# Reordering the folded-weight units so the bias-fold unit runs before the last weight-fold units, with matching changes to its row buffer, the PE/ACT interleave and the store to DRAM

A Trainium2 kernel in raw Bass, reviewed for correctness before it was run.

## The reference

~~~python
import numpy as np
import jax
import jax.numpy as jnp
def _softmax(x, axis=-1):
    return jax.nn.softmax(x, axis=axis)
def _gelu(x):
    return jax.nn.gelu(x, approximate=True)
def _silu(x):
    return jax.nn.silu(x)
def _sigmoid(x):
    return jax.nn.sigmoid(x)
def _layernorm(x, axis=-1, eps=1e-05):
    m = jnp.mean(x, axis=axis, keepdims=True)
    v = jnp.var(x, axis=axis, keepdims=True)
    return (x - m) / jnp.sqrt(v + eps)
def _scatter_add(tgt, idx, src, axis=0):
    return tgt.at[idx].add(src)
def _segment_sum(src, seg, n):
    return jax.ops.segment_sum(src, seg, n)
kernel_name = 'mk_gnn_resnorm_d4_gnn_r8_5e785b'
def setup_inputs(seed: int=0):
    np.random.seed(seed)
    _w = jnp.asarray
    def _rec_inputs():
        import jax
        import jax.numpy as jnp
        _gk = jax.random.key(seed)
        x = -0.0002928 + 1 * jax.random.normal(jax.random.fold_in(_gk, 1), (1024, 512), jnp.float32)
        src = jax.random.randint(jax.random.fold_in(_gk, 2), (32768,), 0, 1024, jnp.int32)
        dst = jnp.minimum((1024 * jax.random.uniform(jax.random.fold_in(_gk, 3), (32768,)) ** 2.0).astype(jnp.int32), 8191)
        _o = jnp.argsort(dst, stable=True)
        src = src[_o]
        dst = dst[_o]
        return (x, src, dst)
    x, src, dst = _rec_inputs()
    def _L0_gnn_setup():
        import jax, jax.numpy as jnp
        import numpy as np
        N_NODES = 1024
        N_EDGES = 32768
        D_IN = 512
        D_OUT = 512
        key = jax.random.key(seed)
        k1, k2, k3 = jax.random.split(key, 3)
        x = jax.random.normal(k1, (N_NODES, D_IN), dtype=jnp.float32)
        edge_index = jax.random.randint(k2, (2, N_EDGES), 0, N_NODES, dtype=jnp.int64)
        weight = jax.random.normal(k3, (D_IN, D_OUT), dtype=jnp.float32)
        bias = jnp.zeros((D_OUT,), dtype=jnp.float32)
        return {'x': x, 'edge_index': edge_index, 'weight': weight, 'bias': bias}
    _L0_gnn_all = _L0_gnn_setup()
    _L0_gnn_in = {k: v for k, v in _L0_gnn_all.items() if k in ('weight', 'bias')}
    del _L0_gnn_all
    def _L1_gnn_setup():
        import jax, jax.numpy as jnp
        import numpy as np
        N_NODES = 1250
        N_EDGES = 20000
        D_IN = 512
        D_HID = 512
        D_OUT = 512
        def _gcn_norm(edge_index, n_nodes):
            loop = jnp.arange(n_nodes, dtype=edge_index.dtype)
            src = jnp.concatenate([edge_index[0], loop])
            dst = jnp.concatenate([edge_index[1], loop])
            deg = jax.ops.segment_sum(jnp.ones_like(dst, dtype=jnp.float32), dst, num_segments=n_nodes)
            dinv = jnp.where(deg > 0, jax.lax.rsqrt(jnp.maximum(deg, 1.0)), 0.0)
            norm = dinv[src] * dinv[dst]
            return (src, dst, norm)
        def _gcn_conv(x, W, b, src, dst, norm, n_nodes):
            xw = x @ W
            msg = xw[src] * norm[:, None]
            out = jax.ops.segment_sum(msg, dst, num_segments=n_nodes)
            return out + b
        key = jax.random.key(seed)
        ks = jax.random.split(key, 8)
        x = jax.random.normal(ks[0], (N_NODES, D_IN), dtype=jnp.float32)
        edge_index = jax.random.randint(ks[1], (2, N_EDGES), 0, N_NODES, dtype=jnp.int64)
        def glorot(k, fan_in, fan_out):
            s = jnp.sqrt(6.0 / (fan_in + fan_out))
            return jax.random.uniform(k, (fan_in, fan_out), dtype=jnp.float32, minval=-s, maxval=s)
        W1 = glorot(ks[2], D_IN, D_HID)
        W2 = glorot(ks[3], D_HID, D_OUT)
        W3 = glorot(ks[4], D_OUT, D_OUT)
        b1 = jnp.zeros((D_HID,), jnp.float32)
        b2 = jnp.zeros((D_OUT,), jnp.float32)
        b3 = jnp.zeros((D_OUT,), jnp.float32)
        return {'x': x, 'edge_index': edge_index, 'W1': W1, 'b1': b1, 'W2': W2, 'b2': b2, 'W3': W3, 'b3': b3}
    _L1_gnn_all = _L1_gnn_setup()
    _L1_gnn_in = {k: v for k, v in _L1_gnn_all.items() if k in ('W1', 'b1', 'W2', 'b2', 'W3', 'b3')}
    del _L1_gnn_all
    def _L2_gnn_setup():
        import jax, jax.numpy as jnp
        import numpy as np
        NEG = -1000000.0
        key = jax.random.key(seed)
        ks = jax.random.split(key, 8)
        N, D_IN, D_Q, D_K, E = (1024, 512, 512, 512, 32768)
        s = 1.0 / np.sqrt(D_IN)
        return {'x': jax.random.normal(ks[0], (N, D_IN), dtype=jnp.float32), 'edge_index': jax.random.randint(ks[1], (2, E), 0, N, dtype=jnp.int64), 'Wq': jax.random.normal(ks[2], (D_IN, D_Q), dtype=jnp.float32) * s, 'bq': jax.random.normal(ks[3], (D_Q,), dtype=jnp.float32) * 0.01, 'Wk': jax.random.normal(ks[4], (D_IN, D_K), dtype=jnp.float32) * s, 'bk': jax.random.normal(ks[5], (D_K,), dtype=jnp.float32) * 0.01, 'Wv': jax.random.normal(ks[6], (D_IN, D_K), dtype=jnp.float32) * s, 'bv': jax.random.normal(ks[7], (D_K,), dtype=jnp.float32) * 0.01}
    _L2_gnn_all = _L2_gnn_setup()
    _L2_gnn_in = {k: v for k, v in _L2_gnn_all.items() if k in ('Wq', 'bq', 'Wk', 'bk', 'Wv', 'bv')}
    del _L2_gnn_all
    def _L3_gnn_setup():
        import jax, jax.numpy as jnp
        import numpy as np
        N_NODES = 1250
        def gcn_conv(x, edge_index, W, b):
            n = x.shape[0]
            h = x @ W
            loop = jnp.arange(n, dtype=edge_index.dtype)
            src = jnp.concatenate([edge_index[0], loop])
            dst = jnp.concatenate([edge_index[1], loop])
            ones = jnp.ones(src.shape[0], dtype=h.dtype)
            deg = jax.ops.segment_sum(ones, dst, num_segments=n)
            dis = jnp.where(deg > 0, jax.lax.rsqrt(deg), 0.0)
            norm = dis[src] * dis[dst]
            msg = h[src] * norm[:, None]
            out = jax.ops.segment_sum(msg, dst, num_segments=n)
            return out + b
        key = jax.random.key(seed)
        k1, k2, k3, k4, k5 = jax.random.split(key, 5)
        num_features, hidden, num_classes = (512, 512, 512)
        x = jax.random.normal(k1, (N_NODES, num_features), dtype=jnp.float32)
        edge_index = jax.random.randint(k2, (2, 20000), 0, N_NODES, dtype=jnp.int64)
        s1 = 1.0 / np.sqrt(num_features)
        s2 = 1.0 / np.sqrt(hidden)
        W1 = jax.random.uniform(k3, (num_features, hidden), jnp.float32, -s1, s1)
        b1 = jnp.zeros((hidden,), jnp.float32)
        W2 = jax.random.uniform(k4, (hidden, num_classes), jnp.float32, -s2, s2)
        b2 = jnp.zeros((num_classes,), jnp.float32)
        return {'x': x, 'edge_index': edge_index, 'W1': W1, 'b1': b1, 'W2': W2, 'b2': b2}
    _L3_gnn_all = _L3_gnn_setup()
    _L3_gnn_in = {k: v for k, v in _L3_gnn_all.items() if k in ('W1', 'b1', 'W2', 'b2')}
    del _L3_gnn_all
    return {'x': x, 'src': src, 'dst': dst, 'L0_gnn_weight': _L0_gnn_in['weight'], 'L0_gnn_bias': _L0_gnn_in['bias'], 'L1_gnn_W1': _L1_gnn_in['W1'], 'L1_gnn_b1': _L1_gnn_in['b1'], 'L1_gnn_W2': _L1_gnn_in['W2'], 'L1_gnn_b2': _L1_gnn_in['b2'], 'L1_gnn_W3': _L1_gnn_in['W3'], 'L1_gnn_b3': _L1_gnn_in['b3'], 'L2_gnn_Wq': _L2_gnn_in['Wq'], 'L2_gnn_bq': _L2_gnn_in['bq'], 'L2_gnn_Wk': _L2_gnn_in['Wk'], 'L2_gnn_bk': _L2_gnn_in['bk'], 'L2_gnn_Wv': _L2_gnn_in['Wv'], 'L2_gnn_bv': _L2_gnn_in['bv'], 'L3_gnn_W1': _L3_gnn_in['W1'], 'L3_gnn_b1': _L3_gnn_in['b1'], 'L3_gnn_W2': _L3_gnn_in['W2'], 'L3_gnn_b2': _L3_gnn_in['b2']}
def reference(x, src, dst, L0_gnn_weight, L0_gnn_bias, L1_gnn_W1, L1_gnn_b1, L1_gnn_W2, L1_gnn_b2, L1_gnn_W3, L1_gnn_b3, L2_gnn_Wq, L2_gnn_bq, L2_gnn_Wk, L2_gnn_bk, L2_gnn_Wv, L2_gnn_bv, L3_gnn_W1, L3_gnn_b1, L3_gnn_W2, L3_gnn_b2):
    import jax
    import jax.numpy as jnp
    def _L0_gnn_ref(x, edge_index, weight, bias):
        import jax, jax.numpy as jnp
        import numpy as np
        N_NODES = 1024
        N_EDGES = 32768
        D_IN = 512
        D_OUT = 512
        n = x.shape[0]
        adj = jnp.zeros((n, n), dtype=x.dtype)
        adj = adj.at[edge_index[0], edge_index[1]].set(1.0)
        adj = adj.at[edge_index[1], edge_index[0]].set(1.0)
        adj = adj + jnp.eye(n, dtype=x.dtype)
        deg = jnp.sum(adj, axis=1)
        dinv = 1.0 / jnp.sqrt(deg)
        adj = adj * dinv[:, None] * dinv[None, :]
        return adj @ (x @ weight) + bias
    def _L1_gnn_ref(x, edge_index, W1, b1, W2, b2, W3, b3):
        import jax, jax.numpy as jnp
        import numpy as np
        N_NODES = 1250
        N_EDGES = 20000
        D_IN = 512
        D_HID = 512
        D_OUT = 512
        def _gcn_norm(edge_index, n_nodes):
            loop = jnp.arange(n_nodes, dtype=edge_index.dtype)
            src = jnp.concatenate([edge_index[0], loop])
            dst = jnp.concatenate([edge_index[1], loop])
            deg = jax.ops.segment_sum(jnp.ones_like(dst, dtype=jnp.float32), dst, num_segments=n_nodes)
            dinv = jnp.where(deg > 0, jax.lax.rsqrt(jnp.maximum(deg, 1.0)), 0.0)
            norm = dinv[src] * dinv[dst]
            return (src, dst, norm)
        def _gcn_conv(x, W, b, src, dst, norm, n_nodes):
            xw = x @ W
            msg = xw[src] * norm[:, None]
            out = jax.ops.segment_sum(msg, dst, num_segments=n_nodes)
            return out + b
        n = x.shape[0]
        src, dst, norm = _gcn_norm(edge_index, n)
        h = _gcn_conv(x, W1, b1, src, dst, norm, n)
        h = _gcn_conv(h, W2, b2, src, dst, norm, n)
        h = _gcn_conv(h, W3, b3, src, dst, norm, n)
        return h
    def _L2_gnn_ref(x, edge_index, Wq, bq, Wk, bk, Wv, bv):
        import jax, jax.numpy as jnp
        import numpy as np
        NEG = -1000000.0
        q = x @ Wq + bq
        k = x @ Wk + bk
        v = x @ Wv + bv
        N = x.shape[0]
        adj = jnp.zeros((N, N), dtype=x.dtype).at[edge_index[0], edge_index[1]].set(1.0)
        a = q @ k.T / jnp.sqrt(jnp.asarray(q.shape[-1], dtype=x.dtype))
        a = a * adj + (1.0 - adj) * NEG
        attn = jax.nn.softmax(a, axis=-1)
        return attn @ v
    def _L3_gnn_ref(x, edge_index, W1, b1, W2, b2):
        import jax, jax.numpy as jnp
        import numpy as np
        N_NODES = 1250
        def gcn_conv(x, edge_index, W, b):
            n = x.shape[0]
            h = x @ W
            loop = jnp.arange(n, dtype=edge_index.dtype)
            src = jnp.concatenate([edge_index[0], loop])
            dst = jnp.concatenate([edge_index[1], loop])
            ones = jnp.ones(src.shape[0], dtype=h.dtype)
            deg = jax.ops.segment_sum(ones, dst, num_segments=n)
            dis = jnp.where(deg > 0, jax.lax.rsqrt(deg), 0.0)
            norm = dis[src] * dis[dst]
            msg = h[src] * norm[:, None]
            out = jax.ops.segment_sum(msg, dst, num_segments=n)
            return out + b
        h = jax.nn.relu(gcn_conv(x, edge_index, W1, b1))
        out = gcn_conv(h, edge_index, W2, b2)
        return out
    edge_index = jnp.stack([src, dst])
    x = _layernorm(x + _L0_gnn_ref(x, edge_index, L0_gnn_weight, L0_gnn_bias), axis=-1)
    x = _layernorm(x + _L1_gnn_ref(x, edge_index, L1_gnn_W1, L1_gnn_b1, L1_gnn_W2, L1_gnn_b2, L1_gnn_W3, L1_gnn_b3), axis=-1)
    x = _layernorm(x + _L2_gnn_ref(x, edge_index, L2_gnn_Wq, L2_gnn_bq, L2_gnn_Wk, L2_gnn_bk, L2_gnn_Wv, L2_gnn_bv), axis=-1)
    x = _layernorm(x + _L3_gnn_ref(x, edge_index, L3_gnn_W1, L3_gnn_b1, L3_gnn_W2, L3_gnn_b2), axis=-1)
    return x
_drawn_inputs = setup_inputs
def setup_inputs(seed=0):
    import zlib
    import numpy as np
    out = dict(_drawn_inputs(seed))
    spreads = {'L0_gnn_bias': (0.0, 0.1),
     'L1_gnn_b1': (0.0, 0.1),
     'L1_gnn_b2': (0.0, 0.1),
     'L1_gnn_b3': (0.0, 0.1),
     'L3_gnn_b1': (0.0, 0.1),
     'L3_gnn_b2': (0.0, 0.1)}
    factors = {'L2_gnn_bq': 29.93, 'L2_gnn_bk': 64.0, 'L2_gnn_bv': 6.245}
    for name, (base, spread) in spreads.items():
        noise = np.random.default_rng([zlib.crc32(name.encode()), seed]).standard_normal(out[name].shape)
        drawn = base * np.exp(spread * noise) if base else spread * noise
        out[name] = jnp.asarray(drawn.astype(out[name].dtype))
    for name, factor in factors.items():
        out[name] = (out[name] * factor).astype(out[name].dtype)
    return out
~~~

## The kernel before

This version passed the check below.

Parts that the change does not touch are left out, as marked.

~~~python
from contextlib import ExitStack
import concourse.bass as bass
from concourse import mybir
ALU = mybir.AluOpType
ACT = mybir.ActivationFunctionType
AX = mybir.AxisListType
F32 = mybir.dt.float32
F32R = mybir.dt.float32r
BF16 = mybir.dt.bfloat16
I32 = mybir.dt.int32
I16 = mybir.dt.int16
U16 = mybir.dt.uint16
P = 128
EPS = 1e-5
NEG = -1000000.0
EXACT = 2048
APART = 4096
CPG = 4
WIN = 24
PAIR = 2
BY_DVE = 2
EARLY = 20 * 200 + 2 * 1024
SHARE = 1280
TURNED = 200
SLOTS = 4
AHEAD = SLOTS - 1
BODY = 16
HALF = 4
ZEROED = 5
def gnn_kernel(nc, x, src, dst, w0, b0, w1, b1, w2, b2, w3, b3, wq, bq, wk, bk, wv, bv, v1, c1, v2, c2, out):
    N, D = x.shape
    E = src.shape[0]
    NB = N // P
    FB = D // P
    G = E // (CPG * P)
    GE = CPG * P
    ROUNDS = (N + WIN - 1) // WIN
    KEYS = NB * WIN
    SPANS = CPG // PAIR
    SCALE = float(D) ** -0.5
    assert N + 2 * WIN <= APART and NB * APART <= 32768
    assert D == 512 and NB == 2 * HALF and G % BODY == 0 and BODY % SLOTS == 0 and SPANS * KEYS <= 512 and SPANS * G <= P
    with ExitStack() as ctx:
        place = [(nc.sbuf_base + 63) // 64 * 64]
        def region(size):
            start = place[0]
            place[0] += (size + 31) // 32 * 32
            assert place[0] <= nc.sbuf_usable_end
            return start
        def at(name, start, shape, dt):
# ... lines 51 to 56 left out
        def sem(name):
            return ctx.enter_context(nc.semaphore(name))
        W = D * FB * 4
# ... lines 60 to 101 left out
        xt_sums = at("xt_sums", r1, [P, 3, 2, D], F32)
        r3 = region(4 * W)
        xw = at("xw", r3, [P, NB, D], F32)
        edge_rows = at("edge_rows", r3 + 2 * W, [G, 2, GE], I32)
        bits = at("bits", r3 + 2 * W + 4096, [G, 2, GE], I32)
        key_rows = at("key_rows", r3 + 2 * W + 8192, [G, 3, GE], F32)
        keyed = at("keyed", r3 + 2 * W, [P, CPG * G], F32)
        lo16 = at("lo16", r3 + 2 * W + 4096, [P, G, BY_DVE], I16)
        key16 = at("key16", r3 + 2 * W + 4608, [P, G, CPG], I16)
        apart = at("apart", r3 + 2 * W + 8192, [P, 3, CPG - BY_DVE, P], BF16)
        link = at("link", r3 + 2 * W, [P, NB, N], BF16)
        deg_row = at("deg_row", r3 + 2 * W, [1, N], F32)
        yb = (at("yb_hi", r3, [P, NB, D], F32R), at("yb_lo", r3 + 2 * W, [P, NB, D], F32R))
        rows_b = at("rows_b", r3 + 2 * W, [P, NB, D], F32)
        vv = at("vv", r3, [P, NB, D], F32)
        tt = at("tt", r3 + 2 * W, [P, FB, N], F32)
        rest_l3 = at("rest_l3", r3, [P, NB, N], F32R)
        r4 = region(W)
        wv_sb = at("wv_sb", r4, [P, FB, D], F32)
        hidden = at("hidden", r4, [P, 4, D], F32)
        probt = at("probt", r4, [P, 2, NB, P], F32)
        at_keys = region(2 * CPG * G * 4)
        edge_key = at("edge_key", at_keys, [P, 2, CPG * G], F32)
        grow = at("grow", at_keys, [2, D], F32)
        bqk_rows = at("bqk_rows", at_keys, [P, 2, D], F32)
        u_rows = nc.dram_tensor("u_rows", [1, D], F32, kind="Internal").ap()
        fold_rows = nc.dram_tensor("fold_rows", [2, D], F32, kind="Internal").ap()
        degrees_kept = nc.dram_tensor("degrees_kept", [1, N], F32, kind="Internal").ap()
        bias0 = sb("bias0", [P, D], F32)
        bias3 = sb("bias3", [P, D], F32)
        biasv = sb("biasv", [P, D], F32)
        biasc1 = sb("biasc1", [P, D], F32)
        biasc2 = bias0
        fold1 = sb("fold1", [P, D], F32)
        fold2 = sb("fold2", [P, D], F32)
        urow = sb("urow", [P, D], F32)
        ident = sb("ident", [P, P], F32)
        identb = sb("identb", [P, P], BF16)
        ones = sb("ones", [P, P], F32)
        ones2 = sb("ones2", [P, 2], F32R)
        col_lo = sb("col_lo", [P, P], I16)
        col_key = at("col_key", r3 + 2 * W + 14336, [P, KEYS, PAIR], I16)
        col_near = at("col_near", r3 + 2 * W + 15872, [P, P, BY_DVE], I16)
        span_at = sb("span_at", [P, ROUNDS], F32)
        bcol = sb("bcol", [P, 2, FB], F32)
        brow = sb("brow", [2 * FB, P], F32)
        ucol = sb("ucol", [P, FB], F32)
        group_lim = sb("group_lim", [G, 3, SPANS], F32)
        group_dia = sb("group_dia", [G, 2 * SPANS, G], F32)
        group_row = sb("group_row", [P, 2, SPANS * G], F32)
        base_at = sb("base_at", [1, SPANS * G], I32)
        rounds_f = sb("rounds_f", [P, ROUNDS + 2], F32)
        flags = sb("flags", [1, 8], I32)
        shift = sb("shift", [P, 1], F32)
        tb = sb("tb", [P, FB], F32)
        gcol = sb("gcol", [P, FB, 2], F32)
        c0 = sb("c0", [P, 1], F32)
        degs = sb("degs", [P, 2, NB], F32)
        degmax = sb("degmax", [P, 2], F32)
# ... lines 161 to 170 left out
        bank = ctx.enter_context(nc.psum_tensor("bank", [P, 8, 512], F32))
# ... lines 172 to 195 left out
        unit_done = sem("unit_done")
        unit_out = sem("unit_out")
        link_set = sem("link_set")
        link_turned = sem("link_turned")
# ... lines 200 to 206 left out
        deg_kept, deg_in = sem("deg_kept"), sem("deg_in")
        fold_kept, fold_in = sem("fold_kept"), sem("fold_in")
        degmax_set = sem("degmax_set")
        big_set = sem("big_set")
# ... lines 211 to 217 left out
        normed = sem("normed")
        biased = sem("biased")
        masks_set = sem("masks_set")
        m_summed, wv_summed, xt_summed, tt_summed = sem("m_summed"), sem("wv_summed"), sem("xt_summed"), sem("tt_summed")
        part_done = sem("part_done")
        act_parts, dve_parts = sem("act_parts"), sem("dve_parts")
        rr_set, mix_biased = sem("rr_set"), sem("mix_biased")
        peak_set = sem("peak_set")
        probs_set = sem("probs_set")
        probs_turned = sem("probs_turned")
        probt_set = sem("probt_set")
        mixed = sem("mixed")
        mixed_out = sem("mixed_out")
        stored = sem("stored")
        def each(kind, h=0):
            return [(kind, f, h) for f in range(FB)]
        def xw_units(first, last):
            return [("xw", j, 0) for j in range(first, last)]
        x_t, q_t, k_t, w1_t = each("xT", 0) + each("xT", 1), each("wqT"), each("wkT"), each("w1T")
        TURNS = [x_t[4:6], x_t[6:], q_t[:2], q_t[2:], k_t[:2], k_t[2:], w1_t[:2], w1_t[2:]]
        along = {n: pair + xw_units(n, n + 1) for n, pair in enumerate(TURNS)}
        UNITS = x_t[:4] + sum((along[n] for n in range(5)), []) + [("bT", 0, 0)] + along[5]
        UNITS += each("m") + along[6] + along[7]
        UNITS += [("bw", 0, 0)] + each("w12") + each("wf") + [("g", 0, 0)]
        NU = len(UNITS)
        upto = {kind: n + 1 for n, (kind, _, _) in enumerate(UNITS)}
        ORDER = []
        for n, (kind, _, _) in enumerate(UNITS):
            if kind == "bw":
                ORDER += [(m, k) for k in range(4) for m in (n, n + 1)]
            elif kind == "xw":
                turns = [(m, k) for m in (n - 2, n - 1) for k in range(4)]
                if n == 6:
                    ORDER += [(n, 0), (n, 1)] + turns[:6] + [(n, 2)] + turns[6:] + [(n, 3)]
                else:
                    for k in range(4):
                        ORDER += turns[2 * k:2 * k + 2] + [(n, k)]
            elif UNITS[n - 1][0] != "bw" and not any(u[0] == "xw" for u in UNITS[n + 1:n + 3]):
                ORDER += [(n, k) for k in range(4)]
        def weight_of(m):
            kind = UNITS[ORDER[m][0]][0]
            return TURNED if kind[-1] == "T" else D // 2 if kind == "bw" else FB * P * 2
        def ended(m):
            return sum(k == 3 for _, k in ORDER[:m])
        pieces = {}
        n, credit = 0, EARLY
        for g in range(-1, G - 1):
            m = n
            while credit > 0 and m < len(ORDER) - 4:
                credit -= weight_of(m)
                m += 1
            pieces[g] = (n, m)
            n = m
            credit = min(credit, 0) + SHARE
        ALONG = n
        UA = max(n for n, _ in ORDER[:ALONG]) + 1
        BEHIND = [m for m in range(ALONG, len(ORDER) - 4) if ORDER[m][0] <= UA]
        REST = [m for m in range(ALONG, len(ORDER) - 4) if ORDER[m][0] > UA]
        assert len(BEHIND) + len(REST) == len(ORDER) - 4 - ALONG and 4 <= len(REST) <= 4 + HALF
        def unit_bank(n):
            if n == NU - 1:
                return bank[:, HALF + 3, :]
            return bank[:, n % 4 + (HALF if n <= UA else 0), :]
        EAGER = NB - 4
        low_cols, high_cols = slice(0, D // 2), slice(D // 2, D)
        y3 = (y3_hi, y3_lo)
        WHO = "DD" "AA" "DD" "DD" "DD" "AA" "AA" "DD" "AA" "DD"
        def freed(s, b):
            who = WHO[s]
            n = HALF * WHO[:s].count(who) + b + 1
            return (act_out if who == "A" else dve_out), n
        TILES = [h * HALF + i for i in range(HALF) for h in range(2)]
        def tile_of(n):
            return TILES[n % NB] if n // NB == 2 else n % NB
        PARTS = [(of, n, m) for of in "tv" for m in ("M1", "M2") for n in range(2)]
        PARTS += [(of, n, m) for of in "tv" for m in ("M6", "M7", "M5", "M3", "M4") for n in range(2)]
        BEFORE_SCORES = len(PARTS)
        PARTS += [("s", n, m) for m in ("M1", "M2", "M6", "M7", "M5", "M3", "M4") for n in range(2)]
        PARTS += [("s", n, m) for n in (2, 3) for m in ("M1", "M2", "M6", "M7", "M5", "M3", "M4")]
        part_at = {part: n + 1 for n, part in enumerate(PARTS)}
        taken_at, taken = {}, {"A": 0, "D": 0}
        for part in PARTS:
# ... lines 300 to 302 left out
        def bank_of(part):
            n = part_at[part] - 1
            return n % 8 if n < BEFORE_SCORES + HALF else n % 4
        def as_rows(of, at_bank):
            return at_bank.rearrange("p (i c) -> p i c", i=2) if of == "v" else at_bank
        def block_of(of, n, name):
            h, w = int(name[2]) - 1, int(name[1]) - 1
# ... lines 310 to 317 left out
        LEFT = {"M1": "A11", "M2": "A12", "M3": "S4", "M4": "A22", "M5": "S1", "M6": "S2", "M7": "S3"}
        block = ctx.enter_context(nc.Block())
        def wview(w):
            return w.rearrange("(c p) n -> p c n", p=P)
        @block.sync
        def _(sp):
            sp.dma_start(edge_rows[:, 0, :], dst.rearrange("(g e) -> g e", e=GE)).then_inc(edges_in, 16)
            sp.dma_start(edge_rows[:, 1, :], src.rearrange("(g e) -> g e", e=GE)).then_inc(edges_in, 16)
            for h in range(2):
                sp.dma_start(xs[:, HALF * h:HALF * (h + 1), :],
                             x[h * D:(h + 1) * D, :].rearrange("(b p) d -> p b d", p=P)).then_inc(x_in[h], 16)
                if h == 0:
                    for k in range(FB):
                        sp.dma_start(w0_sb[:, k, :], w0[k * P:(k + 1) * P, :]).then_inc(w0_in[k], 16)
            sp.dma_start(wq_sb[:], wview(wq)).then_inc(w_in["q"], 16)
            sp.dma_start(wk_sb[:], wview(wk)).then_inc(w_in["k"], 16)
            for n, b in enumerate((b1, b2)):
                sp.dma_start(brow[n * FB:(n + 1) * FB, :], b.rearrange("(c p) -> c p", p=P)).then_inc(cols_in, 16)
            for t, b in ((bias0, b0), (bias3, b3), (biasv, bv), (biasc1, c1)):
                sp.dma_start(t[:], b.partition_broadcast(P)).then_inc(rows_in, 16)
            sp.dma_start(w1_sb[:], wview(w1)).then_inc(w_in["1"], 16)
            sp.wait_ge(unit_done, upto["wqT"])
            sp.dma_start(w2_sb[:], wview(w2)).then_inc(w_in["2"], 16)
            sp.wait_ge(unit_done, upto["wkT"])
            sp.dma_start(w3_sb[:], wview(w3)).then_inc(w_in["3"], 16)
            sp.dma_start(wv_sb[:], wview(wv)).then_inc(w_in["v"], 16)
            sp.wait_ge(unit_out, NU)
            sp.dma_start(fold_rows[:, :], grow[:]).then_inc(fold_kept, 16)
            sp.wait_ge(fold_kept, 16)
            for n, t in enumerate((fold1, fold2)):
                sp.dma_start(t[:], fold_rows[n, :].partition_broadcast(P)).then_inc(fold_in, 16)
            sp.wait_ge(row_out, 1)
            sp.dma_start(degrees_kept[:], deg_row[0:1, :]).then_inc(deg_kept, 16)
            sp.wait_ge(deg_kept, 16)
            sp.dma_start(degs[:, 1, :], degrees_kept[0, :].rearrange("(j p) -> p j", p=P),
                         allow_slow_non_contiguous=True).then_inc(deg_in, 16)
            for n, b in enumerate((bq, bk)):
                sp.dma_start(bqk_rows[:, n, :], b.partition_broadcast(P)).then_inc(bqk_in, 16)
            sp.wait_ge(hs_done, 2 * HALF)
            sp.dma_start(wk_rows[:], wview(wk)).then_inc(wqk_in, 16)
            sp.dma_start(wq_rows[:], wview(wq)).then_inc(wqk_in, 16)
            sp.wait_ge(dots_set, 2 * FB + 1)
            sp.dma_start(u_rows[0, :].rearrange("(c p) -> p c", p=P), ucol[:],
                         allow_slow_non_contiguous=True).then_inc(u_kept, 16)
            sp.wait_ge(u_kept, 16)
            sp.dma_start(urow[:], u_rows[0, :].partition_broadcast(P)).then_inc(u_in, 16)
            sp.wait_ge(part_done, len(PARTS))
            sp.dma_start(v1_sb[:], wview(v1)).then_inc(w_in["v1"], 16)
            sp.dma_start(v2_sb[:], wview(v2)).then_inc(w_in["v2"], 16)
            sp.dma_start(biasc2[:], c2.partition_broadcast(P)).then_inc(rows_in, 16)
            for j in range(NB - 1):
# ... lines 369 to 375 left out
        def _(pool):
            chain = [0]
            def then(ins):
                chain[0] += 1
                ins.then_inc(pool_set, 1)
                pool.wait_ge(pool_set, chain[0])
            then(nc.gpsimd.memset(ident[:], 0.0))
# ... lines 383 to 466 left out
        def _(pe):
            def piece(m):
                n, k = ORDER[m]
                kind, f, h = UNITS[n]
                to = unit_bank(n)
                if k == 0 and n >= 4:
                    pe.wait_ge(unit_out, n - 3 if n < NU - 1 else UA + 1)
                if m == REST[0]:
                    pe.wait_ge(counted, 1)
                first, last = k == 0, k == FB - 1
# ... lines 477 to 490 left out
                elif kind == "m":
                    pe.wait_ge(unit_out, upto["wkT"])
                    mm = pe.matmul(to, wqt[:, k, rows], wkt[:, k, :], start=first, stop=last)
                elif kind == "g":
                    pe.wait_ge(unit_out, upto["bw"])
                    mm = pe.matmul(to[0:2, :], gcol[:, k, :], w3_sb[:, k, :], start=first, stop=last)
                elif kind == "bw":
                    pe.wait_ge(w_in["2"], 16)
                    for c in range(FB):
                        mm = pe.matmul(to[:, k:k + 1], w2_sb[:, c, cols], bcol[:, 0, c:c + 1],
                                       start=c == 0, stop=c == FB - 1)
                elif kind == "xw":
                    pe.wait_ge(w0_in[k], 16)
                    pe.wait_ge(unit_out, k + 1 if f == 0 else FB if f < HALF else upto["xT"])
                    mm = pe.matmul(to, x0t[:, k, rows], w0_sb[:, k, :], start=first, stop=last)
                elif kind == "w12":
                    pe.wait_ge(w_in["2"], 16)
                    pe.wait_ge(unit_out, upto["w1T"])
                    mm = pe.matmul(to, w2_sb[:, k, rows], w1t[:, k, :], start=first, stop=last)
                elif kind == "wf":
                    pe.wait_ge(w_in["3"], 16)
                    pe.wait_ge(unit_out, upto["w12"])
                    mm = pe.matmul(to, w12t[:, k, rows], w3_sb[:, k, :], start=first, stop=last)
                if last:
# ... lines 515 to 557 left out
                with pe.Fori(1, rounds) as r:
                    with pe.Fori(0, G // BODY) as q:
                        for n in range(BODY):
                            pe.wait_ge(win_added, r * G + q * BODY + (n + 3 - SLOTS))
                            for c in range(CPG):
                                if c % PAIR == 0:
                                    pe.wait_ge(hot_set, (r * G + q * BODY) * SPANS + (n * SPANS + c // PAIR + 1))
                                if c == BY_DVE:
                                    pe.wait_ge(act_hot_set, r * G + q * BODY + (n + 1))
                                mm = chunk(n % SLOTS, c)
                            mm.then_inc(win_summed, 1)
                pe.nop()
            def turn_links(h):
                if h == 0:
                    pe.wait_ge(unit_out, UA + 1)
                if h >= 3:
                    pe.wait_ge(sym_max, h - 2)
                to = bank[:, HALF + h % 3, :].bitcast(BF16)
                for j in range(NB):
                    if h == 0:
                        pe.wait_ge(link_set, j + 1)
                    mm = pe.transpose(to[:, j * P:(j + 1) * P], link[:, j, h * P:(h + 1) * P], identb[:])
                mm.then_inc(link_turned, 1)
            for m in BEHIND + REST[:4]:
                piece(m)
            for h in range(NB):
                turn_links(h)
                for m in REST[4 + h:5 + h]:
                    piece(m)
            def rows_step(s, mat, y, lo_from, more=None, before={}):
                for k in range(NB):
                    if k in before:
                        before[k]()
                    pe.wait_ge(lo_set, lo_from + k + 1)
                    if s < 2:
                        pe.wait_ge(sym_set, k + 1)
                    for b in range(HALF):
                        j = HALF * (s % 2) + b
                        if k == 0:
                            bank_free(s, b)
                        to = bank[:, HALF * (s % 2) + b, :]
                        for m in [mat] + ([more] if more is not None else []):
                            for part in range(2):
                                mm = pe.matmul(to, m[:, k, j * P:(j + 1) * P], y[part][:, k, :],
                                               start=k == 0 and part == 0 and m is mat,
                                               stop=k == NB - 1 and part == 1 and (more is None or m is more))
                        if k == NB - 1:
                            mm.then_inc(hs_done, 1)
            def cols_part(s, ks, mat, y, lo_from, more, order):
                half = slice((s % 2) * D, (s % 2 + 1) * D)
                for n in ks:
                    k = order[n]
                    pe.wait_ge(lo_set, lo_from + n + 1)
                    for f in range(FB):
# ... lines 612 to 614 left out
                        for m in [mat] + ([more] if more is not None else []):
                            for part in range(2):
                                mm = pe.matmul(to, y[part][:, k, f * P:(f + 1) * P], m[:, k, half],
                                               start=n == 0 and part == 0 and m is mat,
                                               stop=n == NB - 1 and part == 1 and (more is None or m is more))
                        if n == NB - 1:
                            mm.then_inc(hs_done, 1)
# ... lines 622 to 628 left out
            def bank_free(s, b):
# ... lines 630 to 643 left out
                else:
                    if s == 2 and b == 0:
                        pe.wait_ge(row_out, 1)
                    pe.wait_ge(*freed(s - 2, b))
# ... lines 648 to 683 left out
            def last_unit():
                for m in range(len(ORDER) - 4, len(ORDER)):
                    piece(m)
                pe.wait_ge(unit_out, NU - 1)
            turns = {0: last_unit}
            def degrees():
                pe.wait_ge(adj_set, NB)
                pe.wait_ge(const_set, 2)
                pe.wait_ge(sym_max, NB)
                pe.wait_ge(unit_out, NU)
                degree_row(adj, HALF + 2)
            turns[NB - 1] = degrees
# ... lines 696 to 709 left out
            def layer1(mats):
                more = mats[1] if len(mats) > 1 else None
                cols_steps(2, adj, yb, NB, more)
                for half in range(2):
# ... lines 714 to 726 left out
            def part(of, n, m):
                at = part_at[of, n, m] - 1
                to = bank[:, bank_of((of, n, m)), :]
                a, b = lefts[of][LEFT[m]], right[m]
                if of == "t" and m == "M1" and n == 0:
                    pe.wait_ge(m_summed, 1)
                if of == "v" and m == "M1" and n == 0:
                    pe.wait_ge(wv_summed, 1)
                if at < HALF:
# ... lines 736 to 738 left out
                else:
                    part_taken(PARTS[at - (8 if at < BEFORE_SCORES + 8 else HALF)])
                if of != "s" and m in right_at:
                    pe.wait_ge(xt_summed, right_at[m])
                if of == "s" and m == "M1":
                    pe.wait_ge(dve_parts, taken_at["t", 1, "M2"][1])
                elif of == "s" and m == "M2":
                    pe.wait_ge(dve_parts, taken_at["t", 1, "M4"][1])
                elif of == "s":
# ... lines 748 to 801 left out
            def layer3(mats):
                more = mats[1] if len(mats) > 1 else None
                for n, w in enumerate((v1_sb, v2_sb)):
                    cols_steps(12 + 4 * n, adj, y3, (4 + n) * NB, more, TILES if n == 0 else range(NB))
# ... lines 806 to 808 left out
            with pe.If(big < 1):
                layer3([adj])
            with pe.Else():
                pe.wait_ge(rest_set, 2)
                layer3([adj, rest_l3])
        @block.scalar
        def _(act):
            def copy_unit(n):
                kind, f, h = UNITS[n]
                at_bank = unit_bank(n)
                act.wait_ge(unit_done, n + 1)
                if kind == "w1T" and f == 0:
                    act.wait_ge(unit_done, upto["m"])
                if kind == "xT":
                    ins = nc.scalar.copy(x0t[:, f, h * D:(h + 1) * D], at_bank)
                elif kind == "bT":
                    ins = nc.scalar.copy(bcol[:].rearrange("p n c -> p (n c)"), at_bank[:, 0:2 * FB])
                elif kind == "m":
                    ins = nc.scalar.mul(mfold[:, f, :], at_bank, SCALE)
                elif kind == "bw":
                    nc.scalar.copy(gcol[:, :, 0], bcol[:, 1, :])
                    ins = nc.scalar.copy(gcol[:, :, 1], at_bank[:, 0:FB])
                elif kind == "g":
                    ins = nc.scalar.copy(grow[:], at_bank[0:2, :])
                else:
                    to = {"wqT": wqt, "wkT": wkt, "xw": xw, "w1T": w1t, "w12": w12t,
                          "wf": wfold}[kind]
                    ins = nc.scalar.copy(to[:, f, :], at_bank)
                ins.then_inc(unit_out, 1)
            def distances(g, n):
                for c in range(BY_DVE, CPG):
                    ins = nc.scalar.activation(apart[:, n, c - BY_DVE, :], col_lo[:], ACT.Abs, scale=-1.0,
                                               bias=edge_key[:, 0, bass.ds(g + c * G, 1)])
                ins.then_inc(apart_set, 1)
            def far_one_hots(slot, n, before):
                act.wait_ge(apart_set, before + 1)
                nc.scalar.activation(lo_far[:, slot], apart[:, n], ACT.Relu,
                                     scale=-1.0, bias=ones[:, 0:1]).then_inc(act_hot_set, 1)
            act.wait_ge(const_set, 1)
            nc.scalar.copy(esum[:, 0, 0:1], ones[:, 0:1])
            act.wait_ge(bits_set, 1)
            nc.scalar.copy(key_rows[:, 0, :], bits[:, 0, :]).then_inc(act_rows_set, 1)
            act.wait_ge(bits_set, 2)
            nc.scalar.mul(key_rows[:, 1, :], bits[:, 1, :], float(APART)).then_inc(act_rows_set, 1)
            act.wait_ge(rows_turned, 2)
            nc.scalar.copy(edge_key[:, 0:2, :].rearrange("p a g -> p (a g)"), bank[:, 2, :]).then_inc(edge_set, 1)
            act.wait_ge(const_set, 2)
            act.wait_ge(edge_set, 1)
# ... lines 857 to 859 left out
            for n in range(HALF):
                copy_unit(n)
            for g in range(G):
                if 0 < g < G - 1:
# ... lines 864 to 869 left out
                if g >= 2:
                    for n in range(HALF if g == 2 else ended(pieces[g - 2][0]), ended(pieces[g - 2][1])):
                        copy_unit(n)
            for n in range(ended(pieces[G - 3][1]), ended(ALONG)):
                copy_unit(n)
            act.wait_ge(rounds_set, 1)
            rounds = act.value_load(flags[0:1, 0:1], min_val=1, max_val=ROUNDS)
            with act.If(rounds > 1):
                act.wait_ge(act_hot_set, G)
                with act.Fori(1, rounds) as r:
                    with act.Fori(0, G // BODY) as q:
                        for n in range(BODY):
                            act.wait_ge(win_summed, r * G + q * BODY + (n - SLOTS + 1))
                            distances(q * BODY + n, n % 2)
                            far_one_hots(n % SLOTS, n % 2, r * G + q * BODY + n)
                act.nop()
            def copy_adj(k):
                act.wait_ge(counted, 1)
                nc.scalar.copy(adj[:, k, :], count[:, k, 0:N]).then_inc(adj_copied, 1)
            def high0(k):
                act.wait_ge(dinv0_set, k + 1)
                nc.scalar.activation(ya[0][:, k, :], xw[:, k, :], ACT.Copy, scale=dinv[:, 0, k:k + 1]).then_inc(hi_set, 1)
            for n in range(ended(ALONG), UA + 1):
                copy_unit(n)
            act.wait_ge(unit_done, max(upto["bw"], upto["w12"]))
            for k in range(NB):
                copy_adj(k)
                if k % HALF == 0 and UA + 1 + k // HALF < NU - 1:
                    copy_unit(UA + 1 + k // HALF)
                if 2 <= k < 2 + HALF:
                    high0(k - 2)
            for n in range(UA + 1 + NB // HALF, NU - 1):
                copy_unit(n)
            act.wait_ge(unit_done, NU)
            for k in range(HALF, NB):
                high0(k)
                if k == HALF + 1:
                    copy_unit(NU - 1)
            def copy_cols(s, half, to, bias=None):
                for f in range(FB):
                    act.wait_ge(hs_done, s * HALF + f + 1)
                    at_bank = bank[:, HALF * (s % 2) + f, :]
                    to_f = to[:, f, half * D:(half + 1) * D]
                    if bias is None:
                        nc.scalar.copy(to_f, at_bank).then_inc(act_out, 1)
                    else:
                        nc.scalar.activation(to_f, at_bank, ACT.Identity, bias=bias[:, f:f + 1]).then_inc(act_out, 1)
            def high(y, k, of):
                nc.scalar.activation(y[0][:, k, :], of, ACT.Copy, scale=dinv[:, 1, k:k + 1]).then_inc(hi_set, 1)
            act.wait_ge(dinv_set, 1)
            for k in range(NB):
                act.wait_ge(normed, k + 1)
                high(yb, k, xs[:, k, :])
            for half in range(2):
                for f in range(FB):
                    act.wait_ge(hs_done, (2 + half) * HALF + f + 1)
                    nc.scalar.copy(gt1[:, half * HALF:(half + 1) * HALF, f, :],
                                   bank[:, HALF * half + f, :].rearrange("p (b c) -> p b c", c=P)).then_inc(act_out, 1)
            for s, y, rows in ((4, ya, rows_a), (6, yb, rows_b)):
# ... lines 929 to 931 left out
            def first_part(of, n):
                act.wait_ge(part_done, part_at[of, n, "M1"])
                if of == "s" and n >= 2:
                    act.wait_ge(probs_turned, 2 * n - 3)
                nc.scalar.copy(block_of(of, n, "C12"), as_rows(of, bank[:, bank_of((of, n, "M1")), :])).then_inc(act_parts, 1)
            def exponents(m):
                act.wait_ge(peak_set, m + 1)
# ... lines 939 to 941 left out
            def copy_probs(m):
                act.wait_ge(probs_turned, m + 1)
                if m >= 2:
                    act.wait_ge(mixed, m - 1)
                nc.scalar.copy(probt[:, m % 2, :, :].rearrange("p j q -> p (j q)"),
                               bank[:, HALF:HALF + 2, :].rearrange("p a b -> p (a b)")).then_inc(probt_set, 1)
            def high3(m):
# ... lines 949 to 988 left out
        def _(dve):
            V = nc.vector
            chain = [0]
            def then(ins):
                chain[0] += 1
                ins.then_inc(dve_set, 1)
                dve.wait_ge(dve_set, chain[0])
            then(V.memset(count[:, 0:ZEROED, :].bitcast(F32), 0.0))
# ... lines 997 to 1003 left out
            for n in range(SPANS):
                of_span = slice(n * PAIR * P, (n + 1) * PAIR * P)
                ins = V.tensor_scalar(key_rows[:, 2, of_span], edge_rows[:, 0, of_span], group_lim[:, 0, n:n + 1], None,
                                      ALU.subtract)
            ins.then_inc(rows_set, 1)
            then(V.tensor_tensor(group_lim[:, 2, :], group_lim[:, 1, :], group_lim[:, 0, :], ALU.subtract))
            dve.wait_ge(const_set, 1)
            for n in range(2 * SPANS):
                ins = V.tensor_scalar(group_dia[:, n, :], ident[0:G, 0:G],
                                      group_lim[:, 2 * (n // SPANS), n % SPANS:n % SPANS + 1], None, ALU.mult)
            ins.then_inc(rows_set, 1)
            dve.wait_ge(const_set, 2)
            dve.wait_ge(rows_turned, 3)
# ... lines 1017 to 1060 left out
            SETUP = 3
            with dve.Fori(0, rounds) as r:
                def after(ins, n):
                    ins.then_inc(round_set, 1)
                    dve.wait_ge(round_set, r * SETUP + n)
                after(V.tensor_scalar(key16[:].rearrange("p g c -> p c g"), keyed[:].rearrange("p (c g) -> p c g", c=CPG),
# ... lines 1067 to 1089 left out
            for h in range(NB):
                V.tensor_scalar(link[:, h, :], count[:, h, 0:N], 1.0, None, ALU.min).then_inc(link_set, 1)
            dve.wait_ge(unit_done, max(upto["xw"], upto["m"]))
            dve.wait_ge(link_set, NB)
            for h in range(NB):
# ... lines 1095 to 1102 left out
            dve.wait_ge(rows_in, 16 * 4)
            dve.wait_ge(unit_done, upto["xT"])
            for j in range(NB):
                V.tensor_tensor(xs[:, j, :], xs[:, j, :], bias0[:], ALU.add).then_inc(biased, 1)
# ... lines 1107 to 1127 left out
            def make_rest(rest, turn):
                for h in range(NB):
# ... lines 1130 to 1132 left out
                    dve.wait_ge(rest_part, turn * NB + h + 1)
                    ins = V.tensor_tensor(rest[:, h, own], rest[:, h, own].bitcast(F32), ident[:], ALU.add)
                ins.then_inc(rest_set, 1)
            def take_row(turn, first):
                dve.wait_ge(row_summed, turn + 1)
# ... lines 1138 to 1182 left out
            dve.wait_ge(fold_in, 32)
            for n, y, rows, fold in ((0, ya, rows_a, fold2), (1, yb, rows_b, fold1)):
                for k in range(NB + 1):
                    if k < NB:
# ... lines 1187 to 1199 left out
            def add_part(of, n, m, to, own, f=None):
                dve.wait_ge(part_done, part_at[of, n, m])
                at_bank = as_rows(of, bank[:, bank_of((of, n, m)), :])
                to, own = block_of(of, n, to), block_of(of, n, own)
                if f is not None and of == "t":
                    ins = V.scalar_tensor_tensor(out=to, in0=at_bank, scalar=tb[:, f + n:f + n + 1], in1=own,
                                                 op0=ALU.add, op1=ALU.add)
                else:
                    ins = V.tensor_tensor(to, at_bank, own, ALU.add)
                ins.then_inc(dve_parts, 1)
            def own_done(of, n, m, more=0):
                dve.wait_ge(dve_parts, taken_at[of, n, m][1] + more)
# ... lines 1212 to 1217 left out
            def m7(of, n):
                if of == "s" and n >= 2:
                    dve.wait_ge(probs_turned, 2 * n - 2)
                own_done(of, n, "M6")
# ... lines 1222 to 1231 left out
            def row_terms(first, last):
                for j in range(first, last):
                    dve.wait_ge(normed, NB + j + 1)
                    then(V.tensor_tensor_reduce(out=fold2[:], in0=xs[:, j, :], in1=urow[:], scale=1.0, scalar=0.0,
                                                op0=ALU.mult, op1=ALU.add, accum_out=rr[:, j:j + 1]))
                    V.tensor_scalar(rr[:, j:j + 1], rr[:, j:j + 1], c0[:], None, ALU.add).then_inc(rr_set, 1)
# ... lines 1238 to 1352 left out
            for n, cols in enumerate((low_cols, high_cols)):
# ... lines 1354 to 1356 left out
                dve.wait_ge(dve_out, freed(19, HALF - 1)[1] + n)
                ins = V.bn_stats(stats2[:, n, :], xs[:, j, cols])
            then(ins)
            then(V.bn_aggr(mv[:, j, :], stats2[:].rearrange("p n s -> p (n s)")))
            V.tensor_scalar(veps[:, j:j + 1], mv[:, j, 1:2], EPS, None, ALU.add).then_inc(var_set, 1)
# ... lines 1362 to 1365 left out
_INS = ["x", "src", "dst", "L0_gnn_weight", "L0_gnn_bias", "L1_gnn_W1", "L1_gnn_b1", "L1_gnn_W2", "L1_gnn_b2",
        "L1_gnn_W3", "L1_gnn_b3", "L2_gnn_Wq", "L2_gnn_bq", "L2_gnn_Wk", "L2_gnn_bk", "L2_gnn_Wv", "L2_gnn_bv",
        "L3_gnn_W1", "L3_gnn_b1", "L3_gnn_W2", "L3_gnn_b2"]
def kernel(**inputs):
# ... lines 1370 to 1375 left out
    for name in _INS:
        a = _np.ascontiguousarray(inputs[name])
        arrays[f"in_{name}_dram"] = a
        args.append(nc.dram_tensor(f"in_{name}_dram", a.shape, _mybir.dt.from_np(a.dtype), kind="ExternalInput").ap())
    out = nc.dram_tensor("out_dram", inputs["x"].shape, _mybir.dt.float32, kind="ExternalOutput").ap()
# ... lines 1381 to 1383 left out
~~~

## The change

The two bias-fold rows made by unit "g" are needed early, because they go out to DRAM and come back broadcast as `fold1` and `fold2`. The change puts "g" ahead of the four "wf" units, so that it runs alongside the edge counting, and lets the sync engine store it at `unit_out >= upto["g"]` instead of at the end. Since `edge_key` is still live at that time, `grow` moves into the first two partitions of `fold2`. The eight leftover pieces are now spread one behind each link transpose, and ACT copies the two affected units later to match.

~~~diff
--- before.py
+++ after.py
@@ -121,9 +121,8 @@
         hidden = at("hidden", r4, [P, 4, D], F32)
         probt = at("probt", r4, [P, 2, NB, P], F32)
         at_keys = region(2 * CPG * G * 4)
         edge_key = at("edge_key", at_keys, [P, 2, CPG * G], F32)
-        grow = at("grow", at_keys, [2, D], F32)
         bqk_rows = at("bqk_rows", at_keys, [P, 2, D], F32)
         u_rows = nc.dram_tensor("u_rows", [1, D], F32, kind="Internal").ap()
         fold_rows = nc.dram_tensor("fold_rows", [2, D], F32, kind="Internal").ap()
         degrees_kept = nc.dram_tensor("degrees_kept", [1, N], F32, kind="Internal").ap()
@@ -133,8 +132,9 @@
         biasc1 = sb("biasc1", [P, D], F32)
         biasc2 = bias0
         fold1 = sb("fold1", [P, D], F32)
         fold2 = sb("fold2", [P, D], F32)
+        grow = fold2[0:2, :]
         urow = sb("urow", [P, D], F32)
         ident = sb("ident", [P, P], F32)
         identb = sb("identb", [P, P], BF16)
         ones = sb("ones", [P, P], F32)
@@ -237,9 +237,9 @@
         TURNS = [x_t[4:6], x_t[6:], q_t[:2], q_t[2:], k_t[:2], k_t[2:], w1_t[:2], w1_t[2:]]
         along = {n: pair + xw_units(n, n + 1) for n, pair in enumerate(TURNS)}
         UNITS = x_t[:4] + sum((along[n] for n in range(5)), []) + [("bT", 0, 0)] + along[5]
         UNITS += each("m") + along[6] + along[7]
-        UNITS += [("bw", 0, 0)] + each("w12") + each("wf") + [("g", 0, 0)]
+        UNITS += [("bw", 0, 0)] + each("w12") + [("g", 0, 0)] + each("wf")
         NU = len(UNITS)
         upto = {kind: n + 1 for n, (kind, _, _) in enumerate(UNITS)}
         ORDER = []
         for n, (kind, _, _) in enumerate(UNITS):
@@ -272,9 +272,9 @@
         ALONG = n
         UA = max(n for n, _ in ORDER[:ALONG]) + 1
         BEHIND = [m for m in range(ALONG, len(ORDER) - 4) if ORDER[m][0] <= UA]
         REST = [m for m in range(ALONG, len(ORDER) - 4) if ORDER[m][0] > UA]
-        assert len(BEHIND) + len(REST) == len(ORDER) - 4 - ALONG and 4 <= len(REST) <= 4 + HALF
+        assert len(BEHIND) + len(REST) == len(ORDER) - 4 - ALONG and len(REST) == NB
         def unit_bank(n):
             if n == NU - 1:
                 return bank[:, HALF + 3, :]
             return bank[:, n % 4 + (HALF if n <= UA else 0), :]
@@ -340,10 +340,10 @@
             sp.dma_start(w2_sb[:], wview(w2)).then_inc(w_in["2"], 16)
             sp.wait_ge(unit_done, upto["wkT"])
             sp.dma_start(w3_sb[:], wview(w3)).then_inc(w_in["3"], 16)
             sp.dma_start(wv_sb[:], wview(wv)).then_inc(w_in["v"], 16)
-            sp.wait_ge(unit_out, NU)
-            sp.dma_start(fold_rows[:, :], grow[:]).then_inc(fold_kept, 16)
+            sp.wait_ge(unit_out, upto["g"])
+            sp.dma_start(fold_rows[:, :], grow).then_inc(fold_kept, 16)
             sp.wait_ge(fold_kept, 16)
             for n, t in enumerate((fold1, fold2)):
                 sp.dma_start(t[:], fold_rows[n, :].partition_broadcast(P)).then_inc(fold_in, 16)
             sp.wait_ge(row_out, 1)
@@ -577,13 +577,13 @@
                     if h == 0:
                         pe.wait_ge(link_set, j + 1)
                     mm = pe.transpose(to[:, j * P:(j + 1) * P], link[:, j, h * P:(h + 1) * P], identb[:])
                 mm.then_inc(link_turned, 1)
-            for m in BEHIND + REST[:4]:
+            for m in BEHIND:
                 piece(m)
             for h in range(NB):
                 turn_links(h)
-                for m in REST[4 + h:5 + h]:
+                for m in REST[h:h + 1]:
                     piece(m)
             def rows_step(s, mat, y, lo_from, more=None, before={}):
                 for k in range(NB):
                     if k in before:
@@ -828,9 +828,9 @@
                 elif kind == "bw":
                     nc.scalar.copy(gcol[:, :, 0], bcol[:, 1, :])
                     ins = nc.scalar.copy(gcol[:, :, 1], at_bank[:, 0:FB])
                 elif kind == "g":
-                    ins = nc.scalar.copy(grow[:], at_bank[0:2, :])
+                    ins = nc.scalar.copy(grow, at_bank[0:2, :])
                 else:
                     to = {"wqT": wqt, "wkT": wkt, "xw": xw, "w1T": w1t, "w12": w12t,
                           "wf": wfold}[kind]
                     ins = nc.scalar.copy(to[:, f, :], at_bank)
@@ -893,13 +893,13 @@
                 copy_unit(n)
             act.wait_ge(unit_done, max(upto["bw"], upto["w12"]))
             for k in range(NB):
                 copy_adj(k)
-                if k % HALF == 0 and UA + 1 + k // HALF < NU - 1:
-                    copy_unit(UA + 1 + k // HALF)
+                if k == HALF:
+                    copy_unit(UA + 1)
                 if 2 <= k < 2 + HALF:
                     high0(k - 2)
-            for n in range(UA + 1 + NB // HALF, NU - 1):
+            for n in range(UA + 2, NU - 1):
                 copy_unit(n)
             act.wait_ge(unit_done, NU)
             for k in range(HALF, NB):
                 high0(k)
~~~

## The check

The check is the build for the chip, then a run in the instruction-level simulator with its race detector on. The run must end, and the outputs must be finite and agree with the reference within bounds. The ways it can end:

A. it passes
B. a data race: two accesses to the same memory (SBUF, PSUM or DRAM) that nothing orders, a PSUM bank conflict among them
C. a semaphore race: a wait that different increments can meet, or an increment or clear that is not ordered with a wait and can change what the wait sees
D. deadlock or hang: instructions wait on each other for ever, whether the build finds the cycle, the simulator stops, or the run times out
E. NaN or inf turns up in an output or on the way
F. wrong values: finite, but they differ from the reference by more than the check allows
G. a read of memory that was never written or still holds another tile's data, or an access out of bounds
H. the build refuses the kernel: no space, an operand or instruction that the hardware rules do not allow, or a check of the builder such as low-precision accumulation
I. the chip stops the program with an error

## The review, before the run

**Unit numbering.** NB = 8, G = 64, NU = 43. Units 0–32 are unchanged, bw is 33 and w12 is 34–37. "g" is now 38 and wf is 39–42. Before, wf was 38–41 and "g" was 42.

**Schedule split.** Weight through w12 is 16800 + 32768 + 16384 + 1024 + 16384 = 83360. The budget is 6048 + 63·1280 = 86688, so four more 1024-weight pieces fit and ALONG = 156. All of "g" therefore runs inside the first counting pass. UA = 39, BEHIND is unit 39, and REST is units 40 and 41. That is eight pieces, so `len(REST) == NB` holds.

**Input of "g" (least trusted).** The "g" branch waits only on `pe.wait_ge(unit_out, upto["bw"])`, then reads `gcol[:, k, :]` and `w3_sb[:, k, :]`. The load `sp.dma_start(w3_sb[:], wview(w3)).then_inc(w_in["3"], 16)` is awaited in the "wf" branch: `pe.wait_ge(w_in["3"], 16)`.

In the old order, PE had passed that wait in units 38–41 before reaching "g" at 42. Now "g" at 38 is the first reader of `w3_sb`, and the first wf piece comes after it.

The other waits do not stand in for it:
- Unit 38 at k = 0 waits for `unit_out >= 35`, which is ACT's copies. They depend on PE results and not on the w3 load.
- bw and w12 wait on `w_in["2"]`, a different transfer.
- The load starts after `unit_done >= upto["wkT"]` (22), which orders its start but not its end.

The Trainium skill's page "DMA: Bandwidth & Descriptors" says landed data is known only from the full completion increment, and that a shared queue orders nothing. The data has probably landed by unit 38, so values would look right. Nothing orders the DMA write against the PE read, though, and a race detector reports exactly that. An unseen PE wait on `w_in["3"]` could close this, but the branch-by-branch waits make one unlikely.

**`grow` in `fold2`.** ACT writes it in `copy_unit(38)`, and SP stores it after `unit_out >= 39`. SP then waits `fold_kept >= 16` before the broadcast overwrites `fold2`. The visible scratch use in `row_terms` comes much later. Safe. Leaving `at_keys` was needed, since `distances` still reads `edge_key` in later rounds.

**PSUM banks.**
- "g" uses bank 6, freed by unit 34 (`unit_out >= 35`).
- Unit 39 uses bank 7.
- Units 40 and 41 use banks 0 and 1, after `counted`.
- The last unit uses bank 7 after `unit_out >= 40`.
- `turn_links` uses banks 4–6 after `unit_out >= 40`.
- `last_unit` waits for `unit_out >= 42` before step 0 reuses banks 0–3, and `degrees` waits for 43 before step 1 reuses bank 7.

Safe.

**Deadlock.** ACT copies unit 40 at k = 4, which needs `turn_links(3)` and so `sym_max >= 1`; the old copy of 41 needed the same point. Unit 41 is copied after the loop, giving `unit_out = 42`. PE runs the last unit's pieces before waiting for 42, so ACT's wait for `unit_done >= 43` is met. Copies are 39 in the first pass, then 39, 40, 41 and 42: exactly 43 increments. No cycle visible.

**Region reuse.** `copy_adj(5..7)` used to follow the copy of unit 41 and no longer does. If those chunks of `adj` shared space with `w12t`, that would be a second race. The explicit wait on bw and w12 suggests they do not, but the layout is not shown. `high0(4..7)` stays behind `unit_done >= NU`.

**Numerics and shapes.** The operands and the two-row output are unchanged. PE passes `degrees`, and so `unit_out >= 43`, before layer 1, so `wfold` is complete by then.

Chances: A 9, B 83, C 1, D 2, E 0.5, F 1, G 2.5, H 0.5, I 0.5.
Forecast: B.

## The result

The version failed with a data race.

~~~text
RaceCondition: Single-core race (core 0)
READ(w3_sb_72) without proper synchronization with prior op WRITE(w3_sb_72) that updates w_in_3 to 16, but this READ only waited on w_in_3 >= 0. The prior op is SDMA packets on HWDGE queue of SP (qSPDynamicHW) engines 0,1,2,3,4,5,6,7,8,9,10,11,12,13,14,15 (#18 on engine 0).
Prior Instruction I-173 :  SP DMACopy wait:S[unit_done]>=22 out=[dt.float32@w3_sb_72_set:[[2048, 128], [512, 4], [1, 512]]] in=[dt.float32@in_L1_gnn_W3_dram_set:[[512, 128], [65536, 4], [1, 512]]] queue=qSPDynamicHW mode=Copy oob_is_err=True cce_op=AluOpType.bypass single_packet=False ant_dge_precooked=True  update:S[w_in_3]+=16
Current Instruction I-1390 :  PE Matmult wait:S[unit_out]>=34 out=[dt.float32@bank_set+3072:[[4096, 2], [1, 512]]] in=[dt.float32@w3_sb_72_set:[[2048, 128], [1, 512]], dt.float32@gcol_136_set:[[8, 128], [1, 2]]] start_tensor_calc=True stop_tensor_calc=False tile_size=(128, 32) tile_position=(0, 0) 
~~~

## The repair

A later version passed the same check. Against the failing version:

~~~diff
--- before.py
+++ after.py
@@ -486,18 +486,19 @@
                 elif kind == "bT":
                     if not last:
                         return
                     pe.wait_ge(cols_in, 16 * 2)
                     mm = pe.transpose(to[:, 0:2 * FB], brow[:], ident[0:2 * FB, 0:2 * FB])
                 elif kind == "m":
                     pe.wait_ge(unit_out, upto["wkT"])
                     mm = pe.matmul(to, wqt[:, k, rows], wkt[:, k, :], start=first, stop=last)
                 elif kind == "g":
+                    pe.wait_ge(w_in["3"], 16)
                     pe.wait_ge(unit_out, upto["bw"])
                     mm = pe.matmul(to[0:2, :], gcol[:, k, :], w3_sb[:, k, :], start=first, stop=last)
                 elif kind == "bw":
                     pe.wait_ge(w_in["2"], 16)
                     for c in range(FB):
                         mm = pe.matmul(to[:, k:k + 1], w2_sb[:, c, cols], bcol[:, 0, c:c + 1],
                                        start=c == 0, stop=c == FB - 1)
                 elif kind == "xw":
                     pe.wait_ge(w0_in[k], 16)
~~~

## Why

**The fault.** The change moves unit "g" in front of the four "wf" units:

`UNITS += [("bw", 0, 0)] + each("w12") + [("g", 0, 0)] + each("wf")`

Both kinds read `w3_sb`. Only the "wf" branch waits for its load:

`pe.wait_ge(w_in["3"], 16)`

In the failing version the "g" branch has one wait of its own, `pe.wait_ge(unit_out, upto["bw"])`, which concerns `gcol` and not `w3_sb`. In the old order the wf units (38–41) came before "g" (42) in PE's stream. PE had therefore already waited for the load, and "g" inherited that order. After the change "g" is unit 38 and becomes PE's first reader of `w3_sb`.

**How the message comes about.**
- The bw unit is 33, so `upto["bw"]` is 34. That is the wait printed on I-1390: `wait:S[unit_out]>=34`.
- I-1390 writes two partitions by 512 columns at `bank_set+3072`. 3072 is 6·512, so this is bank 6, where `unit_bank` puts unit 38: 38 % 4 + 4 = 6, since 38 ≤ UA = 39.
- It reads `w3_sb` with no offset and carries `start_tensor_calc=True`. It is therefore the k = 0 matmul of "g".
- I-173 is `sp.dma_start(w3_sb[:], wview(w3)).then_inc(w_in["3"], 16)`, issued behind `unit_done >= upto["wkT"]`, printed as `S[unit_done]>=22`.

The `unit_done` wait orders when the load starts. Its end is announced by `w_in["3"]` reaching 16. At k = 0 PE also waits for `unit_out >= 35`, but that counts ACT's copies, and the report shows that no chain of waits reaching PE carries `w_in["3"]`: "this READ only waited on w_in_3 >= 0". The DMA write and the PE read are unordered, which is the race reported.

**The repair.** One line does all of it: `pe.wait_ge(w_in["3"], 16)` in the "g" branch. PE now waits for the full completion count before its first read of `w3_sb`. The pieces k = 1 to 3 and the wf units follow in the same stream. This cures the order itself and does not merely silence the checker.

The wait closes no cycle. SP's issue of the load depends on `unit_done` reaching 22, which PE raises long before unit 38. The later version passed the check with it.

The lines on `grow` in `fold2`, `len(REST) == NB`, the link-transpose interleave and the moved ACT copies have no part in the fault. They stand unchanged in the version that passed.

**Not settled.** The report does not say whether the bytes had in fact landed when I-1390 read them, so it does not show that any value was wrong. The pieces k = 1 to 3 of "g" lack the wait in the same way, but the report names only the first. What the added wait costs in time is not shown.

## On a chip

It could do harm: by the Trainium skill's page "DMA: Bandwidth & Descriptors", loaded data is known to have landed only at the full semaphore count, so with a late load PE would multiply by stale bytes and `fold1` and `fold2` would be wrong with no error. From the code, the load is issued after 22 finished units and first read in unit 38, so it would probably have landed in most runs; that is an inference, not run on a chip.

## The review in hindsight

The forecast was right in letter, buffer and instruction. The deciding step was to ask, for each operand of the moved unit, which wait had covered it in the old order: "PE had passed that wait in units 38–41 before reaching "g" at 42."

The review then tested the other visible waits near "g" as substitutes. It separated a wait that orders the load's start (`unit_done` 22) from one that orders its end, and noted that `w_in["2"]` belongs to another transfer. Its unit count gave bank 6 and put bw at 33, hence `upto["bw"]` = 34; both agree with the tool's message.

One phrase was too strong. "a shared queue orders nothing" goes past the skill page, which says descriptors of one queue on one engine start in order while their writes may not finish in order. The conclusion does not depend on it.

The open doubt about `copy_adj` and `w12t` sharing space is answered, as far as the check can show, by the later version, which keeps that ACT order and passed.

## What to carry to other kernels

When work is reordered inside one engine's stream, list every operand of the moved piece and find the wait that covers it. A wait written in another branch protects a reader only while that branch runs first. For a DMA-loaded operand, look for a wait on that transfer's own completion semaphore at its full count; a wait that gates the start of the load, or a semaphore of an earlier transfer, does not by itself order the landing. Put the wait in every branch that could be the first reader.
